# A change to a kernel

A Trainium2 kernel in raw Bass. Each change is traced through the code before it is run; then its result is given, and at the end why.

## The inputs

From the reference program:

~~~python
kernel_name = 'mk_metaformer_d2_conv_nchw128_r2_4f5443'
~~~

The reference program's inputs, by name, type and shape:

~~~text
x: float32 [16, 64, 36, 100]
L0_conv_w_d: float32 [64, 64, 1, 9]
L0_conv_w_u: float32 [64, 64, 1, 9]
L0_conv_w_r: float32 [64, 64, 9, 1]
L0_conv_w_l: float32 [64, 64, 9, 1]
L0_ffn_gate_w: float32 [32, 64]
L0_ffn_gate_b: float32 [32]
L0_ffn_weight1: float32 [32, 65, 256]
L0_ffn_weight2: float32 [32, 257, 64]
L1_conv_w_d: float32 [64, 64, 1, 9]
L1_conv_w_u: float32 [64, 64, 1, 9]
L1_conv_w_r: float32 [64, 64, 9, 1]
L1_conv_w_l: float32 [64, 64, 9, 1]
L1_ffn_W: float32 [64, 64]
L1_ffn_V: float32 [64, 64]
L1_ffn_gamma: float32 [64]
L1_ffn_beta: float32 [64]
~~~

## The kernel

This version passes the check below. Parts that the changes do not touch are left out, as marked.

~~~python
import concourse.bass as bass
from concourse import mybir
from contextlib import ExitStack
B, C, H, W = 16, 64, 36, 100
HB = B // 2
S = H * W
HP, WP = H // 2, W // 2
SLOT = S // 2
HALF = (HB + 1) * SLOT
KT = 9
OFFS = (0, -2, -1, 1, 2)
NO = len(OFFS)
# ... lines 13 to 19 stand in the diff
TC = 120
NTC = S // TC
EDGE = 1
SPLIT_TAPS = 2 * 2 * NO * 128
SPLIT_LINES = 4 * HB * (WP + 2 * EDGE)
# ... lines 25 to 31 left out
def metaformer(nc, x, conv_w, gate_w, gate_b, weight1, weight2, rnn_w, rnn_v, gamma, beta, out, t_dram, x1_dram, x2_dram):
# ... lines 33 to 35 left out
    ds = bass.ds
    with ExitStack() as ctx:
        def sb(name, shape):
            return ctx.enter_context(nc.sbuf_tensor(name, shape, fp32))
        def sem(name):
            return ctx.enter_context(nc.semaphore(name))
        img = sb("img", [128, 2 * HALF])
# ... lines 43 to 56 stand in the diff
        pooled = pooled_bns[0:D1, :]
        bns = pooled_bns[:, 0:NG * 2 * NCH * 6]
        ident = sb("ident", [128, 128])
        centre = sb("centre", [128, 128])
        average = sq[:, 0:128]
        gate_lhg = sb("gate_lhg", [128, 2 * 128])
        gate = gate_lhg[:, :]
# ... lines 64 to 70 stand in the diff
        wbd = sb("wbd", [128, 128])
        gb = sb("gb", [64, 2])
        bnm = sb("bnm", [128, 16])
        fold = sb("fold", [128, 128])
        warm = sb("warm", [1, 1])
        idle = ctx.enter_context(nc.sbuf_tensor("idle", [128, 512], mybir.dt.bfloat16))
        eps = sb("eps", [128, 5])
        ones = sb("ones", [1, B])
        PS = [ctx.enter_context(nc.psum_tensor(f"ps{i}", [128, 512], fp32)) for i in range(8)]
        def half(buf, h):
            return buf[h * 64:(h + 1) * 64]
# ... lines 82 to 90 left out
        stage = [xl[:, 5952 + j * SEG * HB:5952 + (j + 1) * SEG * HB].rearrange("p (t b) -> p t b", b=HB) for j in range(2)]
        swap = [xl[0:64, LEFT + h * HB * WP:LEFT + (h + 1) * HB * WP].rearrange("p (b j) -> p b j", b=HB) for h in range(2)]
        column = [xl[:, LEFT + (2 * WP + h * HP) * HB:LEFT + (2 * WP + (h + 1) * HP) * HB].rearrange("p (b j) -> p b j", b=HB) for h in range(2)]
        taps_part = [split[:, p * 2 * NO * 128:(p + 1) * 2 * NO * 128] for p in range(2)]
        def split_line(h, part):
            n = HB * (WP + 2 * EDGE)
            a = SPLIT_TAPS + (2 * h + part) * n
            return split[:, a:a + n].rearrange("p (b j) -> p b j", b=HB)
# ... lines 99 to 105 stand in the diff
            b, a = (3, e - 28) if e < 31 else (5, 0)
            return slots[0:D1, 1, b, 16 * C + a * HID:16 * C + (a + 1) * HID]
        def w2_at(c, e):
            return slots[:, 1, 1 + 2 * (2 * c + e // 16), (e % 16) * C:(e % 16 + 1) * C]
# ... lines 110 to 115 left out
        setup_dma, consts, gate_t, gate_ready = sem("setup_dma"), sem("consts"), sem("gate_t"), sem("gate_ready")
        centre_ready, pick_ready, spread_ready = sem("centre_ready"), sem("pick_ready"), sem("spread_ready")
        wdma, wtr, wcp, taps_ready = ([sem(f"{n}{l}") for l in range(2)] for n in ("wdma", "wtr", "wcp", "taps_ready"))
        class Norm:
            def __init__(self, n):
                self.loaded = [sem(f"ln{n}_loaded{r}") for r in range(RING)]
                if n > 0:
                    self.stored = [sem(f"ln{n}_stored{r}") for r in range(RING)]
                    self.summed = sem(f"ln{n}_summed")
                    self.mixed = sem(f"ln{n}_mixed")
                if n in (1, 3):
                    self.copied = sem(f"ln{n}_copied")
                    self.taken = sem(f"ln{n}_taken")
                self.centred = sem(f"ln{n}_centred")
                self.squared = sem(f"ln{n}_squared")
                self.var = sem(f"ln{n}_var")
# ... lines 132 to 139 stand in the diff
        state = [[sem(f"state{l}_{h}") for h in range(2)] for l in range(2)]
        hi = [[sem(f"hi{l}_{h}") for h in range(2)] for l in range(2)]
        lo = [[sem(f"lo{l}_{h}") for h in range(2)] for l in range(2)]
        taps_hi, taps_lo = ([sem(f"{n}{l}") for l in range(2)] for n in ("taps_hi", "taps_lo"))
        conv = [[sem(f"conv{l}_{h}") for h in range(2)] for l in range(2)]
        relaid = [[sem(f"relaid{l}_{h}") for h in range(2)] for l in range(2)]
        put_back = [[sem(f"put_back{l}_{h}") for h in range(2)] for l in range(2)]
        top_max, top_found, exp_done, replaced, inverse, kept_top, prob_ready = (
            sem(n) for n in ("top_max", "top_found", "exp_done", "replaced", "inverse", "kept_top", "prob_ready"))
        prob_saved = sem("prob_saved")
# ... lines 150 to 157 stand in the diff
        pool_done = sem("pool_done")
        passed = sem("passed")
        step_mm, step_y, seg_done, x2_in, added, out_st = (
            sem(n) for n in ("step_mm", "step_y", "seg_done", "x2_in", "added", "out_st"))
        staged, filled = sem("staged"), sem("filled")
        SPREAD = (PS[4], PS[7])
# ... lines 164 to 178 left out
        SIDE = (LOW, HIGH)
        FIRST_SLOT = (0, 1)
# ... lines 181 to 199 left out
        SRC = [nat(x), nat(x), nat(t_dram), nat(x1_dram)]
        DST = [None, nat(t_dram), nat(x1_dram), nat(x2_dram)]
        EPS = [EPS_C, EPS_T, EPS_C, EPS_T]
        N2 = 2 * NCH
        def index(u, k):
            g, d, v = u
            return g * N2 + (d * N2 + v * NCH + k)
# ... lines 207 to 239 left out
        def stat_rows(v, k):
            return 2 * v + k % 2, 2 * (k // 2)
        def token_pieces(k):
            a, b = k * CH, (k + 1) * CH
            if b <= SLOT:
                return [(0, 0, a, CH)]
            if a >= SLOT:
                return [(0, 1, a - SLOT, CH)]
            return [(0, 0, a, SLOT - a), (SLOT - a, 1, 0, b - SLOT)]
        def slot_tokens(z, b, a, m):
            return slots[:, z, ds(b, 1), a:a + m].rearrange("p b t -> p (b t)")
        def whole(b):
            return slots[:, :, ds(b, 1), :].rearrange("p z b t -> p z (b t)")
# ... lines 253 to 258 stand in the diff
        def sp_norm(sp, i, meanwhile=None):
            st = ln[i]
            def turn(g, final=False):
                at = [batch(i, (g, v // 2, v % 2)) for v in range(2 if final else 3)]
                if not final:
                    at = [sp.snap(b) for b in at]
                def chunk(t, n, h):
                    v, k = n // NCH, n % NCH
                    return t[h, :, ds(at[v], 1), k * CH:(k + 1) * CH].rearrange("c b t -> c (b t)")
                for n in range(N2):
                    r = n % RING
                    if DST[i] is None:
                        sp.wait_ge(st.centred, g * N2 + (n + 1))
                        own(sp)
                    else:
                        sp.wait_ge(st.summed, g * N2 + (n + 1))
                        for h in range(2):
                            sp.dma_start(chunk(DST[i], n, h), half(sums, h)[:, r * CH:(r + 1) * CH]).then_inc(st.stored[r], 16)
                    if not final or n + RING < N2:
                        for h in range(2):
                            sp.dma_start(half(ring, h)[:, r * CH:(r + 1) * CH], chunk(SRC[i], n + RING, h)
                                         ).then_inc(st.loaded[r], 16)
            for r in range(RING):
                for h in range(2):
                    sp.dma_start(half(ring, h)[:, r * CH:(r + 1) * CH],
                                 SRC[i][h, :, batch(i, (0, 0, 0)), r * CH:(r + 1) * CH]).then_inc(st.loaded[r], 16)
            with sp.Fori(0, NG - 1) as g:
                turn(g)
            turn(NG - 1, final=True)
            if meanwhile:
                meanwhile()
# ... lines 290 to 295 stand in the diff
                         weight1[e0:e0 + n].rearrange("e d h -> d e h")).then_inc(ew_dma, 16)
        def load_b2(sp, e0, n):
            sp.dma_start(b2_at(e0, n).rearrange("p (e o) -> p e o", e=n),
                         weight2[e0:e0 + n, HID:D2, :].rearrange("e p o -> p e o")).then_inc(ew_dma, 16)
        def load_w2(sp, part):
            c, e0 = part // 2, 16 * (part % 2)
            sp.dma_start(slots[:, 1, 1 + 2 * part, 0:16 * C].rearrange("p (e o) -> p e o", e=16),
                         weight2[e0:e0 + 16, c * 128:(c + 1) * 128, :].rearrange("e p o -> p e o")).then_inc(ew_dma, 16)
        def early_weights(sp):
            sp.wait_ge(ln[1].copied, NG * N2)
# ... lines 306 to 312 left out
            sp.wait_ge(prob_ready, 2 * NG)
# ... lines 314 to 321 left out
        def _(sp):
            sp.dma_start(graw[:, :], gate_w).then_inc(setup_dma, 16)
            for q in range(4):
                sp.dma_start(gbias[q * E:(q + 1) * E, :], gate_b.rearrange("(e a) -> e a", a=1)).then_inc(setup_dma, 16)
            sp_taps(sp, 0)
            sp.dma_start(wraw_r[:, 0:64], rnn_w).then_inc(rdma, 16)
# ... lines 328 to 338 stand in the diff
                sp.dma_start(x2b, nat_all(x2_dram)[:, :, ds(i * (BODY * SEG), BODY * SEG)]).then_inc(x2_in, 16)
                sp.wait_ge(added, i * BODY + (BODY + 2))
                sp.dma_start(nat_all(out.rearrange("b c h w -> b c (h w)"))[:, :, ds(i * (BODY * SEG), BODY * SEG)],
                             ob).then_inc(out_st, 16)
            sp.wait_ge(out_st, 16 * (NIT + 1))
        def stage_segment(pool, j, z, t):
            own(pool)
            pool.tensor_copy(stage[j].rearrange("p t b -> p b t"), slots[:, z, 0:HB, ds(t, SEG)]).then_inc(staged, 1)
        @block.gpsimd
        def _(pool):
# ... lines 349 to 365 left out
            alone(pool.memset(pick[:, :], 0.0))
            for h in range(2):
                alone(pool.memset(half(pick, h)[:, 126 + h:127 + h], 1.0 / C))
# ... lines 369 to 394 stand in the diff
            with pool.Fori(0, SLOT_SEGS // 2 - 1) as q:
                for j in range(2):
                    pool.wait_ge(filled, q * 2 + (j + 1))
                    stage_segment(pool, j, 0, q * (2 * SEG) + (j + 2) * SEG)
            with pool.Fori(0, SLOT_SEGS // 2) as q:
# ... lines 400 to 414 left out
        def pe_norm(pe, i, before=None, after=None, ending=None):
            st = ln[i]
            source = sums if DST[i] is not None else ring
            def phase(units):
                for n in range(NCH):
                    u, k, prev = behind(n, 0, units)
                    if u:
                        r = k % RING
                        if before:
                            for m in ((0, 1) if k == 0 else (k + 1,)):
                                if m < NCH:
                                    before(u, m)
                        if i == 0:
                            pe.wait_ge(st.loaded[r], (ring_use(u, k) + 1) * LANDED)
                        else:
                            pe.wait_ge(st.summed, index(u, k + 1))
                        if k >= RING or prev:
                            pe.wait_ge(st.kept, index(u, k - RING + 1))
                        pe.matmul(PS[r][:, 0:CH], centre[:, :], source[:, r * CH:(r + 1) * CH], start=True, stop=True
                                  ).then_inc(st.centred, 1)
                    u, k, prev = behind(n, SCALE, units)
                    if u:
                        q, p = stat_rows(u[2], k)
                        if i == 0 and k == 0 and not (prev or units[0][1]):
                            pe.wait_ge(spread_ready, 1)
                        if k == 0:
                            pe.wait_ge(st.rstd, units_before(u) * PIECES + PIECES)
                        if k >= 2 or prev:
                            pe.wait_ge(st.normed, index(u, k - 1))
                        for part in range(2):
                            last = pe.matmul(SPREAD[(u[2] * NCH + k) % 2][:, 0:CH], spread[32 * q:32 * q + 32, p * 64:p * 64 + 128],
                                             rparts[32 * q:32 * q + 32, part * CH:(part + 1) * CH],
                                             start=(part == 0), stop=(part == 1))
                        last.then_inc(st.spread, 1)
                    u, k, prev = behind(n, 2, units)
                    if u:
                        q, p = stat_rows(u[2], k)
                        c0 = 126 - 32 * (q % 2) - p
                        j = (u[2] * NCH + k) % 2
                        pe.wait_ge(st.squared, index(u, k + 1))
                        pe.matmul(PS[3][u[2] * 64:(u[2] + 1) * 64, 0:CH], pick[:, c0:c0 + 64], sq[:, j * CH:(j + 1) * CH],
                                  start=(k == 0), stop=(k == NCH - 1)).then_inc(st.var, 1)
                    u, k, prev = behind(n, SCALE + 2, units)
# ... lines 458 to 463 stand in the diff
                    acc = banks[h][:, 0:HB * WP].rearrange("p (b j) -> p b j", b=HB)
                    def products(tap_part, line_part):
                        for d in OFFS:
                            t0 = (k * NO + d + 2) * 128
                            j0, j1 = (0, WP) if abs(d) < 2 else (max(0, -d), min(WP, WP - d))
# ... lines 469 to 496 left out
        def logits(pe, u, k, prev):
# ... lines 498 to 500 left out
            if k >= 2:
                pe.wait_ge(ln[1].taken, g * NCH + (k - 1))
            pe.wait_ge(ln[1].normed, index(u, k + 1))
# ... lines 504 to 506 left out
            last.then_inc(ln[1].mixed, 1)
        def pooling(pe, g):
            for c in range(NTC + 2):
# ... lines 510 to 512 left out
                if c < NTC:
                    bank = PS[5 + c % RING]
                    if c >= RING:
                        pe.wait_ge(tt_ready[(c - RING) % 2], g * (NTC // 2) + ((c - RING) // 2 + 1))
# ... lines 517 to 521 left out
                if c >= 2:
                    m = c - 2
                    pe.wait_ge(tt_ready[m % 2], g * (NTC // 2) + (m // 2 + 1))
                    o = (m % RING) * 384
                    for v in range(2):
                        last = pe.matmul(PS[0][v * 64:(v + 1) * 64, 0:128], tt[:, o + v * 64:o + (v + 1) * 64],
                                         tt[:, o + 128 + v * 128:o + 256 + v * 128], start=(m == 0), stop=(m == NTC - 1))
                    last.then_inc(pool_mm, 1)
            pe.wait_ge(pool_kept, g + 1)
# ... lines 531 to 547 stand in the diff
                pe.wait_ge(ln[3].taken, index(u, k - 1))
            pe.wait_ge(ln[3].normed, index(u, k + 1))
            for o, z, a, m in token_pieces(k):
                last = pe.matmul(PS[5 + n % 2][:, o:o + m], wbd[:, :], slot_tokens(z, batch(3, u), a, m), start=True, stop=True)
            last.then_inc(ln[3].mixed, 1)
# ... lines 553 to 562 left out
        def _(pe):
            pe.wait_ge(consts, 1)
            pe.wait_ge(setup_dma, 80)
            pe.transpose(PS[7][0:C, 0:E], graw[:, :], ident[0:E, 0:E]).then_inc(gate_t, 1)
            pe.wait_ge(rdma, 64)
            pe.wait_ge(gate_ready, 1)
            for a in range(2):
                last = pe.transpose(PS[7][0:64, 64 + a * 64:128 + a * 64], wraw_r[:, a * 64:(a + 1) * 64], ident[0:64, 0:64])
            last.then_inc(rnn_t, 1)
            pe_taps(pe, 0)
# ... lines 573 to 579 stand in the diff
            pe.wait_ge(ew_dma, 16 * 14)
            pv = pooled[:, :].rearrange("p (b e) -> p e b", e=E)
            for e in range(E):
                for c in range(2):
                    last = pe.matmul(PS[e // 16][:, (e % 16) * 32 + c * 16:(e % 16) * 32 + (c + 1) * 16],
                                     w1_at(e)[:, c * 128:(c + 1) * 128], pv[:, e, :], start=True, stop=True)
                if e % 16 == 15:
                    last.then_inc(hid_mm, 1)
            pe_taps(pe, 1)
            eo = PS[2][0:64, :].rearrange("p (b e) -> p e b", e=E)
            for e in range(E):
                if e % 16 == 0:
                    pe.wait_ge(hid_act, e // 16 + 1)
# ... lines 593 to 595 left out
                last = pe.matmul(eo[:, e, :], b2_at(e), ones[:, 0:B], start=False, stop=True)
            last.then_inc(eo_mm, 1)
            pe.wait_ge(outt_ready, 1)
            for g in range(NG):
# ... lines 600 to 606 stand in the diff
            pe.wait_ge(bn_dve, 1)
            pe.matmul(PS[7][:, 0:1], fold[:, :], bnm[:, 0:1], start=True, stop=True).then_inc(bn_pe, 1)
            pe.wait_ge(bn_dve, 2)
            pe.matmul(PS[7][:, 2:3], fold[:, :], bnm[:, 3:4], start=True, stop=True).then_inc(bn_pe, 1)
# ... lines 611 to 650 left out
        def act_relayout(act, l):
            SWAPS = 3
            def pair_part(h, side, m, row):
                rows = img[SIDE[side][0]:SIDE[side][1], h * HALF:(h + 1) * HALF].rearrange("p (b m x) -> p b m x", m=HP, x=W)
                s0 = FIRST_SLOT[l]
# ... lines 656 to 699 left out
        def column_at(l, h, x):
            s0 = FIRST_SLOT[l]
            return cols_view(ALL, h)[:, s0:s0 + HB, :, ds(x, 1)].rearrange("p b j x -> p b (j x)")
        def act_norm(act, i, copy=False, ending=None):
            st = ln[i]
            def natural(u, k):
                r = k % RING
                if k >= RING or u[1] or u[2]:
                    act.wait_ge(st.stored[r], ring_use(u, k) * LANDED)
                    own(act)
                slot = batch(i, u) + FIRST_SLOT[i // 2]
                for h in range(2):
                    for hp in range(2):
                        rows = half(sums, h)[:, r * CH:(r + 1) * CH].rearrange("p (r j v) -> p r v j", j=WP, v=2)
                        src = cols_view(SIDE[hp], h)[:, ds(slot, 1), k * (CH_ROWS // 2):(k + 1) * (CH_ROWS // 2), :]
                        last = act.activation(rows[:, hp::2, :, :], src.rearrange("p b j (v x) -> p (b j) v x", v=2), ACT.Copy)
                last.then_inc(st.copied, 1)
            def phase(units):
                for n in range(NCH):
                    u, k, prev = behind(n, 0, units)
                    if u and copy:
                        natural(u, k)
                    u, k, prev = behind(n, 1, units)
                    if u:
                        j = (u[2] * NCH + k) % 2
                        act.wait_ge(st.centred, index(u, k + 1))
                        if k >= 2 or prev:
                            act.wait_ge(st.var, index(u, k - 1))
                        act.activation(sq[:, j * CH:(j + 1) * CH], PS[k % RING][:, 0:CH], ACT.Square).then_inc(st.squared, 1)
                        act.activation(xl[:, u[2] * S + k * CH:u[2] * S + (k + 1) * CH], PS[k % RING][:, 0:CH], ACT.Copy
                                       ).then_inc(st.kept, 1)
# ... lines 731 to 739 stand in the diff
                last = act.activation(spare[:, z, a:a + m], PS[5 + k % 2][:, o:o + m], ACT.Identity, bias=gbias[:, 0:1])
            last.then_inc(ln[1].taken, 1)
        def route(act, g):
            for k in range(NCH):
# ... lines 744 to 747 left out
            act.activation(whole(2 * g), spare, ACT.Exp, bias=stat[:, 0:1], accum_out=stat[:, 1:2]).then_inc(exp_done, 1)
# ... lines 749 to 752 left out
            act.activation(tt_pool, PS[0][:, 0:128], ACT.Copy).then_inc(pool_kept, 1)
# ... lines 754 to 759 left out
            act.wait_ge(prob_saved, g + 1)
            own(act)
        def sums_stored(eng, g):
            for r in range(RING):
                eng.wait_ge(ln[1].stored[r], g * (LANDED * N2 // RING) + LANDED * N2 // RING)
            own(eng)
        def take_transposed(eng, g, c, move):
            eng.wait_ge(transposed, g * NTC + (c + 1))
            if c >= RING:
                eng.wait_ge(pool_mm, g * NTC + (c - RING + 1))
            move(tt[:, (c % RING) * 384:(c % RING + 1) * 384], PS[5 + c % RING][0:TC, 0:384]).then_inc(tt_ready[c % 2], 1)
        @block.scalar
        def _(act):
# ... lines 773 to 779 stand in the diff
            for j in range(2):
# ... lines 781 to 791 stand in the diff
            act.wait_ge(rnn_ready, 1)
            act.activation(warm[:, :], ones[0:1, 0:1], ACT.Sigmoid)
            with act.Fori(0, NIT) as i:
# ... lines 795 to 819 left out
        def dve_norm(dve, i, later=None, ending=None):
            st = ln[i]
            def total(u, k):
                r = k % RING
                dve.wait_ge(st.loaded[r], (ring_use(u, k) + 1) * LANDED)
                if i == 2:
                    if k >= RING or u[1] or u[2]:
                        dve.wait_ge(st.stored[r], ring_use(u, k) * LANDED)
                    dve.wait_ge(st.mixed, index(u, k + 1))
                    add = PS[5 + (u[2] * NCH + k) % 2][:, 0:CH]
                else:
                    dve.wait_ge(st.copied, index(u, k + 1))
                    add = sums[:, r * CH:(r + 1) * CH]
                dve.tensor_tensor(sums[:, r * CH:(r + 1) * CH], add, ring[:, r * CH:(r + 1) * CH], ALU.add).then_inc(st.summed, 1)
            def scale(u, k, at):
                c0 = u[2] * S + k * CH
                xc, rs = xl[:, c0:c0 + CH], SPREAD[(u[2] * NCH + k) % 2][:, 0:CH]
                dve.wait_ge(st.spread, index(u, k + 1))
                if i in (0, 2):
                    for h in range(2):
                        for wp in range(2):
                            dst = rows_view(SIDE[wp], h)[:, ds(at, 1), k * CH_ROWS:(k + 1) * CH_ROWS, :]
                            parity = (lambda t: half(t, h).rearrange("p (r j e) -> p r j e", j=WP, e=2)[:, :, :, wp])
                            last = dve.tensor_tensor(dst.rearrange("p b r j -> p (b r) j"), parity(xc), parity(rs), ALU.mult)
                elif i == 1:
                    last = dve.tensor_tensor(xc, xc, rs, ALU.mult)
                else:
                    for o, z, a, c in token_pieces(k):
                        last = dve.tensor_tensor(slot_tokens(z, batch(i, u), a, c), xc[:, o:o + c], rs[:, o:o + c], ALU.mult)
                last.then_inc(st.normed, 1)
            def phase(units):
# ... lines 851 to 855 left out
                for n in range(NCH):
# ... lines 857 to 861 left out
                    if v:
                        w0, w1 = CH * piece // PIECES, CH * (piece + 1) // PIECES
                        done = units_before(v) * PIECES + (piece + 1)
                        r0, high, low = half(rstd, v[2])[:, w0:w1], half(rparts, v[2])[:, w0:w1], half(rparts, v[2])[:, CH + w0:CH + w1]
                        dve.wait_ge(st.std, units_before(v) + 1)
                        dve.reciprocal(r0, r0).then_inc(st.inverse, 1)
# ... lines 868 to 873 left out
                    if v:
                        dve.wait_ge(st.inverse, done)
                        own(dve)
                        dve.tensor_copy(high, r0).then_inc(st.high, 1)
                    u, k, _ = behind(n, SCALE + 3, units)
                    if u and later:
                        later(u, k)
                    if v:
                        dve.wait_ge(st.high, done)
# ... lines 883 to 888 stand in the diff
            dve.max(top8[:, :], spare).then_inc(top_max, 1)
            dve.wait_ge(top_max, g + 1)
            dve.tensor_scalar(stat[:, 0:1], top8[:, 0:1], -1.0, None, ALU.mult).then_inc(top_found, 1)
            other = slots[:, :, 1, :]
            dve.match_replace(other, top8[:, :], spare, GONE).then_inc(replaced, 1)
            dve.wait_ge(exp_done, g + 1)
            own(dve)
            dve.reciprocal(stat[:, 2:3], stat[:, 1:2]).then_inc(inverse, 1)
            dve.wait_ge(replaced, g + 1)
            own(dve)
            def keep_top(z):
                dve.scalar_tensor_tensor(out=spare[:, z], in0=other[:, z], scalar=GONE / 2, in1=whole(2 * g)[:, z],
                                         op0=ALU.is_lt, op1=ALU.mult).then_inc(kept_top, 1)
            def scale(z):
                dve.wait_ge(kept_top, g * 2 + (z + 1))
                if z == 0:
                    dve.wait_ge(inverse, g + 1)
                own(dve)
                dve.tensor_scalar(spare[:, z], spare[:, z], stat[:, 2:3], None, ALU.mult).then_inc(prob_ready, 1)
# ... lines 908 to 921 left out
        def row_at(l, h, r):
            s0 = FIRST_SLOT[l]
# ... lines 924 to 970 left out
        def bn_take(dve, u, k):
            g, d, v = u
            dve.wait_ge(ln[3].mixed, index(u, k + 1))
# ... lines 974 to 976 left out
        def _(dve):
            dve.wait_ge(consts, 1)
            dve.tensor_tensor(centre[:, :], ident[:, :], average[:, :], ALU.subtract).then_inc(centre_ready, 1)
            dve.wait_ge(gate_t, 1)
            for v in range(2):
                for h in range(2):
                    c0 = v * 128 + v * 64 + h * E
                    last = dve.tensor_copy(half(gate, h)[:, c0:c0 + E], PS[7][0:C, 0:E])
            last.then_inc(gate_ready, 1)
            dve.wait_ge(rnn_t, 1)
            for h in range(2):
# ... lines 988 to 1008 stand in the diff
                ins.then_inc(bn_step, 1)
                dve.wait_ge(bn_step, n)
            dve.wait_ge(ln[3].taken, NG * N2)
# ... lines 1012 to 1014 left out
            dve.scalar_tensor_tensor(out=bnm[:, 3:4], in0=bnm[:, 2:3], scalar=bnm[:, 2:3], in1=bnm[:, 1:2],
                                     op0=ALU.mult, op1=ALU.add).then_inc(bn_dve, 1)
# ... lines 1017 to 1021 left out
            dve.tensor_scalar(wrow, wraw_r[:, 0:64], bnm[0:64, 6:7], None, ALU.mult).then_inc(bn_dve, 1)
# ... lines 1023 to 1032 left out
            with dve.Fori(0, NIT) as i:
                dve.wait_ge(x2_in, i * 16 + 16)
                dve.wait_ge(out_st, i * 16 + 16)
                for s in range(BODY):
                    dve.wait_ge(seg_done, i * BODY + (s + 2))
                    dve.tensor_tensor(ob[:, :, s * SEG:(s + 1) * SEG], x2b[:, :, s * SEG:(s + 1) * SEG], yb[0:64, s % 2, :, :],
                                      ALU.add).then_inc(added, 1)
# ... lines 1040 to 1062 left out
~~~

## The check

Each version is built for the chip and then run in the instruction-level simulator with its race detector on. The run must end, and the outputs must be finite and agree with the reference within bounds. A version can fail by a data race, a semaphore race, a deadlock, NaN or inf, wrong values, a read of memory that it has not written, or a refusal by the build. The simulator fills memory that was never written with NaN and refuses most reads of bytes that still belong to an earlier tile.

## Change 1, to the kernel above

~~~diff
--- before.py
+++ after.py
@@ -13,7 +13,9 @@
 CH_ROWS = 4
 CH = CH_ROWS * W
 NCH = H // CH_ROWS
+UNIT = 2 * CH
 RING = 3
+SQUARES = 8
 LANDED = 2 * 16
 E, D1, HID, D2, TOPK = 32, C + 1, 256, 257, 8
 NG = 4
@@ -43,14 +45,16 @@
         with nc.sbuf_tensor("split", [128, SPLIT_TAPS + SPLIT_LINES], fp32r) as split:
             pass
         xl = sb("xl", [128, 2 * S])
-        ring = sb("ring", [128, RING * CH])
+        ring = sb("ring", [128, RING * UNIT])
         sq = sb("sq", [128, 2 * CH])
-        sums = sb("sums", [128, RING * CH])
+        sums = sb("sums", [128, RING * UNIT])
         rparts = ctx.enter_context(nc.sbuf_tensor("rparts", [128, 2 * CH], fp32r))
-        rstd = sb("rstd", [128, CH])
+        rstd = sb("rstd", [128, 2 * CH])
         pick = sb("pick", [128, 254])
         spread = ctx.enter_context(nc.sbuf_tensor("spread", [128, 5 * 128], fp32r))
         taps = sb("taps", [128, 4 * NO * 128])
+        spread32 = sb("spread32", [128, 5 * 128])
+        squares = [xl[:, j * CH:(j + 1) * CH] for j in range(SQUARES)]
         tt = sums[0:TC, 0:RING * 384]
         tt_pool = sq[:, 0:128]
         pooled_bns = sb("pooled_bns", [128, B * E])
@@ -64,7 +68,7 @@
         gbias = sb("gbias", [128, 1])
         top8 = sb("top8", [128, TOPK])
         stat = sb("stat", [128, 8])
-        lhg = gate_lhg[:, :]
+        lhw = gate_lhg[:, :]
         graw = sb("graw", [E, C])
         vt = sb("vt", [65, 64])
         wraw_r = sb("wraw_r", [64, 128])
@@ -99,7 +103,6 @@
         def line_pairs(h, part, a=0, b=WP):
             return split_line(h, part)[:, :, EDGE + a:EDGE + b]
         slots = img[:, :].rearrange("p (z b t) -> p z b t", z=2, b=HB + 1)
-        lh = slots[:, 0, 1, 0:2 * NG * 128]
         def w1_at(e):
             if e < 28:
                 return slots[0:D1, 0, 1 + 2 * (e // 7), (e % 7) * HID:(e % 7 + 1) * HID]
@@ -132,8 +135,9 @@
                 self.kept = sem(f"ln{n}_kept")
                 self.std = sem(f"ln{n}_std")
                 self.inverse = sem(f"ln{n}_inverse")
-                self.high = sem(f"ln{n}_high")
-                self.rstd = sem(f"ln{n}_rstd")
+                if n in (1, 3):
+                    self.high = sem(f"ln{n}_high")
+                    self.rstd = sem(f"ln{n}_rstd")
                 self.spread = sem(f"ln{n}_spread")
                 self.normed = sem(f"ln{n}_normed")
         ln = [Norm(i) for i in range(4)]
@@ -150,8 +154,8 @@
         transposed, pool_mm, pool_kept, pool_tr, pool_read = (
             sem(n) for n in ("transposed", "pool_mm", "pool_kept", "pool_tr", "pool_read"))
         tt_ready = [sem(f"tt_ready{j}") for j in range(2)]
-        ew_dma, hid_mm, hid_act, eo_mm, outt_ready, lh_zero, lh_tr, lh_ready, lhg_ready = (
-            sem(n) for n in ("ew_dma", "hid_mm", "hid_act", "eo_mm", "outt_ready", "lh_zero", "lh_tr", "lh_ready", "lhg_ready"))
+        ew_dma, hid_mm, hid_act, eo_mm, outt_ready, lh_tr, lh_ready = (
+            sem(n) for n in ("ew_dma", "hid_mm", "hid_act", "eo_mm", "outt_ready", "lh_tr", "lh_ready"))
         rdma, rnn_t, rnn_w_ready, bn_pe, bn_dve, bn_step, rnn_ready = (
             sem(n) for n in ("rdma", "rnn_t", "rnn_w_ready", "bn_pe", "bn_dve", "bn_step", "rnn_ready"))
         bn_std = sem("bn_std")
@@ -253,6 +257,24 @@
         spare = slots[:, :, HB, :]
         def own(eng):
             eng.sem_inc(passed, 1)
+        UNITS = NG * NCH
+        LAG = NCH + 3
+        XC = {0: (0, 1, 2, 4), 2: (0, 1, 2)}
+        VAR, MIX, SPREAD32 = 3, (4, 5), (6, 7)
+        def group_of(i, n):
+            g, k = n // NCH, n % NCH
+            return (g if i == 0 else NG - 1 - g), k
+        def unit_of(buf, r):
+            return buf[:, r * UNIT:(r + 1) * UNIT]
+        def parity_of(t, wp):
+            return t.rearrange("p (r j e) -> p r j e", j=WP, e=2)[:, :, :, wp]
+        def rows_of(i, n, h):
+            g, k = group_of(i, n)
+            s0 = FIRST_SLOT[i // 2] + 2 * g
+            rows = img[:, h * HALF:(h + 1) * HALF].rearrange("p (b x) -> p b x", b=HB + 1)
+            return rows[:, s0:s0 + 2, k * CH // 2:(k + 1) * CH // 2]
+        def pair(t):
+            return t.rearrange("p (v x) -> p v x", v=2)
         NIT = S // (BODY * SEG)
         SLOT_SEGS = SLOT // SEG
         block = ctx.enter_context(nc.Block())
@@ -290,6 +312,28 @@
             if DST[i] is not None:
                 for r in range(RING):
                     sp.wait_ge(st.stored[r], LANDED * NG * (N2 // RING))
+        def sp_row_norm(sp, i):
+            st = ln[i]
+            def tokens(t, n, h):
+                g, k = group_of(i, n)
+                return t[h, :, 2 * g:2 * g + 2, k * CH:(k + 1) * CH]
+            def load(n):
+                for h in range(2):
+                    sp.dma_start(pair(half(unit_of(ring, n % RING), h)), tokens(SRC[i], n, h)).then_inc(st.loaded[n % RING], 16)
+            for n in range(RING):
+                load(n)
+            for n in range(UNITS):
+                if DST[i] is None:
+                    sp.wait_ge(st.centred, 2 * n + 2)
+                else:
+                    sp.wait_ge(st.summed, 2 * n + 2)
+                    for h in range(2):
+                        sp.dma_start(tokens(DST[i], n, h), pair(half(unit_of(sums, n % RING), h))).then_inc(st.stored[n % RING], 16)
+                if n + RING < UNITS:
+                    load(n + RING)
+            if DST[i] is not None:
+                for r in range(RING):
+                    sp.wait_ge(st.stored[r], LANDED * UNITS // RING)
         def load_w1(sp, e0, n):
             slot = slots[0:D1, 0, 1 + 2 * (e0 // 7), 0:n * HID] if e0 < 28 else slots[0:D1, 1, 3 if n > 1 else 5, 16 * C:16 * C + n * HID]
             sp.dma_start(slot.rearrange("p (e h) -> p e h", e=n),
@@ -328,11 +372,11 @@
             sp.dma_start(wraw_r[:, 64:128], rnn_v).then_inc(rdma, 16)
             sp.dma_start(gb[:, 0:1], gamma.rearrange("(e a) -> e a", a=1)).then_inc(rdma, 16)
             sp.dma_start(gb[:, 1:2], beta.rearrange("(e a) -> e a", a=1)).then_inc(rdma, 16)
-            sp_norm(sp, 0)
+            sp_row_norm(sp, 0)
             sp_norm(sp, 1, meanwhile=lambda: early_weights(sp))
             sp.wait_ge(pool_read, NG)
             sp_taps(sp, 1)
-            sp_norm(sp, 2)
+            sp_row_norm(sp, 2)
             sp_norm(sp, 3)
             sp.wait_ge(rnn_ready, 1)
             with sp.Fori(0, NIT) as i:
@@ -369,26 +413,18 @@
             ones_at = sums[:, 0:5 * 128]
             alone(pool.memset(ones_at, 0.0))
             pool.sem_inc(pick_ready, 1)
-            for v in range(2):
-                for k in range(NCH):
+            for q in range(4):
+                for p in range(0, 10, 2):
                     for h in range(2):
-                        q, p = stat_rows(v, k)
                         part = ones_at[:, p * 64 + h * 64:p * 64 + (h + 1) * 64]
                         alone(pool.affine_select(out=part, in_=part, compare_op=ALU.not_equal, fill=1.0, base=-(32 * q + p + h),
                                                  pattern=[[0, 64]], channel_multiplier=1))
-            pool.tensor_copy(spread[:, :], ones_at).then_inc(spread_ready, 1)
+            pool.tensor_copy(spread[:, :], ones_at)
+            pool.tensor_copy(spread32[:, :], ones_at).then_inc(spread_ready, 1)
             with pool.Fori(0, NG) as g:
                 pool.wait_ge(prob_ready, g * 2 + 2)
                 own(pool)
                 pool.tensor_copy(whole(2 * g), spare).then_inc(prob_saved, 1)
-            pool.wait_ge(eo_mm, 1)
-            pool.memset(lh, 0.0).then_inc(lh_zero, 1)
-            pool.wait_ge(lh_ready, 1)
-            pool.tensor_copy(lhg[:, :], lh[:, (NG - 1) * 256:NG * 256]).then_inc(lhg_ready, 1)
-            with pool.Fori(0, NG - 1) as g:
-                pool.wait_ge(ln[2].summed, g * N2 + N2)
-                own(pool)
-                pool.tensor_copy(lhg[:, :], lh[:, ds(g * -256 + (NG - 2) * 256, 256)]).then_inc(lhg_ready, 1)
             pool.wait_ge(rnn_ready, 1)
             for j in range(2):
                 stage_segment(pool, j, 0, j * SEG)
@@ -458,6 +494,71 @@
                     if u and after:
                         after(u, k, prev)
             pipeline(pe, i, phase, ending)
+        def pe_row_norm(pe, i):
+            st = ln[i]
+            def mix(n):
+                g, k = group_of(i, n)
+                for v in range(2):
+                    if n:
+                        pe.wait_ge(st.summed, 2 * n + v - 1)
+                    for h in range(2):
+                        q = 2 * v + h
+                        for o, z, a, m in token_pieces(k):
+                            last = pe.matmul(PS[MIX[v]][h * 64:(h + 1) * 64, o:o + m], lhw[32 * q:32 * q + 32, g * 64:(g + 1) * 64],
+                                             slots[32 * q:32 * q + 32, z, 2 * g, a:a + m], start=True, stop=True)
+                    last.then_inc(st.mixed, 1)
+            def spread_out(n):
+                g, k = n // NCH, n % NCH
+                p = 2 * (k // 2)
+                if k == 0:
+                    pe.wait_ge(st.inverse, g + 1)
+                for h in range(2):
+                    q = 2 * (k % 2) + h
+                    if n:
+                        pe.wait_ge(st.normed, 2 * n + h - 1)
+                    pe.matmul(PS[SPREAD32[h]][:, 0:CH], spread32[32 * q:32 * q + 32, p * 64:p * 64 + 128],
+                              rstd[32 * q:32 * q + 32, (g % 2) * CH:(g % 2 + 1) * CH], start=True, stop=True).then_inc(st.spread, 1)
+            def take_mean(n):
+                if DST[i] is None:
+                    pe.wait_ge(st.loaded[n % RING], (n // RING + 1) * LANDED)
+                else:
+                    pe.wait_ge(st.summed, 2 * n + 2)
+                source = unit_of(ring if DST[i] is None else sums, n % RING)
+                for h in range(2):
+                    j = 2 * n + h
+                    if j >= len(XC[i]):
+                        pe.wait_ge(st.kept, j - len(XC[i]) + 1)
+                    for wp in range(2):
+                        last = pe.matmul(PS[XC[i][j % len(XC[i])]][wp * 64:(wp + 1) * 64, 0:CH].rearrange("p (r j) -> p r j", j=WP),
+                                         half(centre, h)[:, h * 64:(h + 1) * 64], parity_of(half(source, h), wp), start=True, stop=True)
+                    last.then_inc(st.centred, 1)
+            def variances(n):
+                g, k = n // NCH, n % NCH
+                if k % 2 == 0 and k < NCH - 1:
+                    return
+                pe.wait_ge(st.squared, 2 * n + 2)
+                if k == 1 and g:
+                    pe.wait_ge(st.std, g)
+                for m in ((n - 1, n) if k % 2 else (n,)):
+                    km = m % NCH
+                    c0 = 126 - 2 * (km // 2)
+                    for h in range(2):
+                        q = 2 * (km % 2) + h
+                        pe.matmul(PS[VAR][32 * q:32 * q + 32, 0:CH], pick[:, c0:c0 + 32], squares[(2 * m + h) % SQUARES],
+                                  start=(km < 2), stop=(km >= NCH - 2)).then_inc(st.var, 1)
+            if i == 2:
+                pe.wait_ge(lh_ready, 1)
+                pe.wait_ge(prob_saved, NG)
+                mix(0)
+            for n in range(UNITS + LAG):
+                if n >= LAG:
+                    spread_out(n - LAG)
+                if i == 2 and n + 1 < UNITS:
+                    mix(n + 1)
+                if n < UNITS:
+                    take_mean(n)
+                if 0 < n <= UNITS:
+                    variances(n - 1)
         def pe_rows(pe, l, k):
             def step(s, banks):
                 for h in range(2):
@@ -531,17 +632,6 @@
             own(pe)
             pe.transpose(PS[1][:, 0:128], tt_pool, ident[:, :]).then_inc(pool_tr, 1)
             pe.wait_ge(pool_read, g + 1)
-        def mixture(pe, u, k):
-            g, d, v = u
-            n = v * NCH + k
-            if n == 0:
-                pe.wait_ge(lhg_ready, g + (d + 1))
-            if n >= 2:
-                pe.wait_ge(ln[2].summed, index(u, k - 1))
-            for o, z, a, m in token_pieces(k):
-                last = pe.matmul(PS[5 + n % 2][:, o:o + m], lhg[:, (1 - v) * 128:(2 - v) * 128],
-                                 slot_tokens(z, g * -2 + (HB - 2 - 2 * d), a, m), start=True, stop=True)
-            last.then_inc(ln[2].mixed, 1)
         def rnn_input(pe, u, k, prev):
             n = u[2] * NCH + k
             if k >= 2 or prev:
@@ -573,7 +663,8 @@
             pe.wait_ge(wcp[0], 6)
             pe.wait_ge(centre_ready, 1)
             pe.wait_ge(pick_ready, 1)
-            pe_norm(pe, 0)
+            pe.wait_ge(spread_ready, 1)
+            pe_row_norm(pe, 0)
             pe_layer(pe, 0)
             pe.wait_ge(gate_ready, 1)
             pe_norm(pe, 1, after=lambda *at: logits(pe, *at), ending=lambda g: pooling(pe, g))
@@ -600,7 +691,7 @@
                 last = pe.transpose(PS[3][:, g * 64:(g + 1) * 64], outt[:, g * 128:(g + 1) * 128], ident[0:64, 0:64])
             last.then_inc(lh_tr, 1)
             pe.wait_ge(wcp[1], 6)
-            pe_norm(pe, 2, before=lambda u, k: mixture(pe, u, k))
+            pe_row_norm(pe, 2)
             pe_layer(pe, 1)
             pe.wait_ge(rnn_w_ready, 1)
             pe_norm(pe, 3, after=lambda *at: rnn_input(pe, *at))
@@ -731,9 +822,28 @@
                     u, k, prev = behind(n, 3, units)
                     if u and k == NCH - 1:
                         act.wait_ge(st.var, index(u, NCH))
-                        act.activation(half(rstd, u[2]), half(PS[3], u[2])[:, 0:CH], ACT.Sqrt, bias=half(eps, u[2])[:, i:i + 1]
+                        act.activation(half(rstd, u[2])[:, 0:CH], half(PS[3], u[2])[:, 0:CH], ACT.Sqrt, bias=half(eps, u[2])[:, i:i + 1]
                                        ).then_inc(st.std, 1)
             pipeline(act, i, phase, ending)
+        def act_row_norm(act, i):
+            st = ln[i]
+            for n in range(UNITS + 2):
+                if n < UNITS:
+                    for h in range(2):
+                        j = 2 * n + h
+                        xc = PS[XC[i][j % len(XC[i])]][:, 0:CH]
+                        act.wait_ge(st.centred, j + 1)
+                        if j >= SQUARES:
+                            act.wait_ge(st.var, j - SQUARES + 1)
+                        act.activation(squares[j % SQUARES], xc, ACT.Square).then_inc(st.squared, 1)
+                        act.activation(rows_of(i, n, h), pair(xc), ACT.Copy).then_inc(st.kept, 1)
+                m = n - 2
+                if m >= 0 and m % NCH == NCH - 1:
+                    g = m // NCH
+                    act.wait_ge(st.var, 2 * m + 2)
+                    if g >= 2:
+                        act.wait_ge(st.spread, 2 * NCH * (g - 1))
+                    act.activation(rstd[:, (g % 2) * CH:(g % 2 + 1) * CH], PS[VAR][:, 0:CH], ACT.Sqrt, bias=eps[:, i:i + 1]).then_inc(st.std, 1)
         def take_logits(act, g, k):
             act.wait_ge(ln[1].mixed, g * NCH + (k + 1))
             for o, z, a, m in token_pieces(k):
@@ -773,7 +883,7 @@
             act.wait_ge(setup_dma, 80)
             act.wait_ge(consts, 1)
             act.wait_ge(taps_ready[0], 1)
-            act_norm(act, 0)
+            act_row_norm(act, 0)
             split_taps(act, 0)
             act_layer(act, 0)
             act_norm(act, 1, copy=True, ending=lambda g: route(act, g))
@@ -781,11 +891,11 @@
                 act.wait_ge(hid_mm, j + 1)
                 act.activation(hidden[:, j * 512:(j + 1) * 512], PS[j][:, :], ACT.Gelu).then_inc(hid_act, 1)
             act.wait_ge(taps_ready[1], 1)
-            act_norm(act, 2)
+            act_row_norm(act, 2)
             split_taps(act, 1)
             act_layer(act, 1)
             for r in range(RING):
-                act.wait_ge(ln[2].stored[r], LANDED * NG * (N2 // RING))
+                act.wait_ge(ln[2].stored[r], LANDED * UNITS // RING)
             act_norm(act, 3, copy=True)
             act.wait_ge(bn_pe, 2)
             act.activation(bnm[0:64, 4:5], PS[7][0:64, 2:3], ACT.Sqrt, bias=eps[0:64, 4:5]).then_inc(bn_std, 1)
@@ -883,6 +993,35 @@
                         own(dve)
                         dve.tensor_tensor(low, r0, high, ALU.subtract).then_inc(st.rstd, 1)
             pipeline(dve, i, phase, ending)
+        def dve_row_norm(dve, i):
+            st = ln[i]
+            def total(n):
+                r = n % RING
+                dve.wait_ge(st.loaded[r], (n // RING + 1) * LANDED)
+                if n >= RING:
+                    dve.wait_ge(st.stored[r], n // RING * LANDED)
+                    dve.wait_ge(st.centred, 2 * (n - RING) + 2)
+                for v in range(2):
+                    dve.wait_ge(st.mixed, 2 * n + v + 1)
+                    dve.tensor_tensor(unit_of(sums, r)[:, v * CH:(v + 1) * CH], PS[MIX[v]][:, 0:CH],
+                                      unit_of(ring, r)[:, v * CH:(v + 1) * CH], ALU.add).then_inc(st.summed, 1)
+            def scale(n):
+                for h in range(2):
+                    dve.wait_ge(st.spread, 2 * n + h + 1)
+                    rows = rows_of(i, n, h)
+                    dve.wait_ge(st.kept, 2 * n + h + 1)
+                    dve.tensor_tensor(rows, rows, pair(PS[SPREAD32[h]][:, 0:CH]), ALU.mult).then_inc(st.normed, 1)
+            def invert(g):
+                r0 = rstd[:, (g % 2) * CH:(g % 2 + 1) * CH]
+                dve.wait_ge(st.std, g + 1)
+                dve.reciprocal(r0, r0).then_inc(st.inverse, 1)
+            for n in range(UNITS + LAG):
+                if i == 2 and n < UNITS:
+                    total(n)
+                if n >= LAG:
+                    scale(n - LAG)
+                if 3 <= n < UNITS + 3 and n % NCH == 2:
+                    invert(n // NCH - 1)
         def dve_route(dve, g):
             dve.wait_ge(ln[1].taken, g * NCH + NCH)
             own(dve)
@@ -988,21 +1127,15 @@
                 dve.tensor_copy(half(wbd, h)[:, h * 64:(h + 1) * 64], PS[7][0:64, 64:128])
             dve.tensor_copy(vt[0:64, :], PS[7][0:64, 128:192]).then_inc(rnn_w_ready, 1)
             dve_taps(dve, 0)
-            dve_norm(dve, 0)
+            dve_row_norm(dve, 0)
             dve_layer(dve, 0)
             dve_norm(dve, 1, ending=lambda g: dve_route(dve, g))
             dve_taps(dve, 1)
             dve.wait_ge(eo_mm, 1)
             dve.tensor_copy(outt, PS[2][0:64, :]).then_inc(outt_ready, 1)
-            dve.wait_ge(lh_zero, 1)
             dve.wait_ge(lh_tr, 1)
-            for g in range(NG):
-                for v in range(2):
-                    for h in range(2):
-                        p, c0 = v * 64 + h * E, (2 * g + v) * 128 + h * 64
-                        last = dve.tensor_copy(lh[p:p + E, c0:c0 + 64], PS[3][p:p + E, g * 64:(g + 1) * 64])
-            last.then_inc(lh_ready, 1)
-            dve_norm(dve, 2)
+            dve.tensor_copy(lhw, PS[3][:, 0:NG * 64]).then_inc(lh_ready, 1)
+            dve_row_norm(dve, 2)
             dve_layer(dve, 1)
             dve_norm(dve, 3, later=lambda u, k: bn_take(dve, u, k))
             def link(ins, n):
~~~

### Trace

1. Hunks in order.
   - Constants `UNIT = 800` and `SQUARES = 8`.
   - `ring` and `sums` grow to 2400 words, `rstd` to 800. `spread32` is new, and `squares` are eight 400-word views of `xl`.
   - `lhg` becomes `lhw`; `lh`, `lh_zero` and `lhg_ready` go.
   - `high`/`rstd` semaphores exist only for norms 1 and 3.
   - New helpers: `group_of`, `rows_of`, `pair`.
   - `sp_row_norm`: ring DMAs. Pool: `spread32` is written, the `lh` block goes.
   - `pe_row_norm`: banks 0,1,2,4 or 0,1,2 (XC), 3 (VAR), 4,5 (MIX), 6,7 (SPREAD32).
   - `act_row_norm`, `dve_row_norm`; the `ln[2].stored` wait changes; `lhw` is filled by one copy.

2. Space, in bytes per partition. img 129600, xl 28800, ring 9600, sq 3200, sums 9600, rparts 3200, rstd 3200, pick 1016, spread 2560, taps 10240, spread32 2560, pooled_bns 2048 give 205624. ident, centre and gate_lhg add 2048: 207672. gbias, top8, stat 68; graw, vt, wraw_r, wbd 1536; gb, bnm, fold, warm, idle, eps, ones 1696: 210972. The Trainium skill's SBUF page gives about 208 KiB usable, 212992. Rounding small tensors to 32 bytes adds about 100. `split` (16896) is released before `xl`. About 1.9 KiB stays free, unless a left-out line allocates more.

3. Does the mean matmul have matching shapes? `parity_of(half(source, h), wp)` takes 800 columns to [64, 8, 50]; the output is 400 columns viewed the same way. `half(centre, h)[:, h*64:(h+1)*64]` is one diagonal block. Out partitions are wp*64, bank by j. `pair(xc)` is [128, 2, 200]; `rows_of` is two slots × 200 (4 rows × 50). Last k=8: 1600 to 1800, exactly SLOT. They agree.

4. Statistics rows. `c0 = 126 - 2*(km//2)` with M=32 puts half wp in row 32q + 2(k//2) + wp, q = 2(k%2)+h. `spread32` at p = 2(k//2) holds ones at row 32q+p+wp for columns p*64+wp*64; p=8 ends at 640, the width. All five p and four q are filled. Start flags: even k uses quadrants 0,1, started at k=0 and stopped at 8; odd k uses quadrants 2,3, started at 1 and stopped at 7. Could one start clear the other's bits? The Trainium skill's PSUM page makes the zero region bank × written quadrant, so no. M=32 writes every row the Sqrt reads; zero rows become sqrt(eps).

5. Squares ring. j=8 waits `var` ≥ 1; unit 0's increments come from `variances(1)` at PE step 2. In the middle, j=36 (n=18) waits 29, unit 14's first, issued by PE step 16 at the latest. PE step n waits `kept` j-2 with three banks, which needs ACT only through unit n-1, whose squares need units up to n-5. No cycle. Increments follow unit then h, so `var` = 2m+h+1 holds across the deferred pairs.

6. VAR reuse. Group 1's start is in `variances(10)` at PE step 11, behind `std` ≥ 1. ACT does that Sqrt at step 10 after unit 10, waiting `var` 18, issued at PE step 9. Group 2's Sqrt waits `spread` ≥ 18, group 0 done at PE step 20; ACT reaches it at step 28. Reachable.

7. DVE timeline. `invert` runs at n = 11, 20, 29, 38 for groups 0 to 3; n=2 is excluded. `scale(0)` at n=12 waits `spread` 1 from PE step 12, which waits `inverse` 1. `total(12)`, ahead of it, needs mix(12) from PE step 11, ahead of `spread_out(0)`. Last: `scale(35)` at n=47. `normed` guards are 2n+h-1: n=1, h=0 needs 1, the previous read of bank 6. Correct.

8. MIX guard: unit n, v waits `summed` 2n+v-1, the previous read of bank 4+v. Bank 4 gets row tiles q=0 and 1 with nothing between; is that a collision? h=0 writes partitions 0-63, h=1 writes 64-127. The skill's measured collision between row tiles is in one bank × quadrant, and these quadrants are disjoint. Its quoted vendor sentence is broader, so some doubt remains. The two XC matmuls in one bank share a row tile, and the two spread matmuls use different banks.

9. Mixture operands. Gate columns `v*64 + h*E` place probabilities at 32(2v+h), as q reads. `PS[3][:, g*64...]` held the same partitions for the old `lh` blocks, so `lhw` carries the weights without zeros. Old v=0 used block 1 with the descending odd batch; new v runs ascending with DMA batches 2g, 2g+1. Both select one batch.

10. Is a probability slot overwritten early? Group g reads slot 2g and writes 2g+1, 2g+2. Descending, group 2 writes slot 6 only after `centred` of unit 9; PE's program order and unit 9's `summed` put group 3's mixes earlier. Slot 8 is `spare`, but PE waits `prob_saved` NG before any of this. Expert weights in slot 7 were consumed before `lh_tr`.

11. In-place img rows: ACT Copy raises `kept`; DVE waits `kept` 2n+h+1, then multiplies. XC bank reuse waits `kept`, behind the Square on the same strict-FIFO engine.

12. DMA counts. Each r gets 12 stores × 32 = 384 = `LANDED * UNITS // RING`, in SP and ACT alike. `total(3)` waits `stored` 32, the first use's two halves, plus `centred` 2 for PE's read. Ring reload follows `summed` 2n+2, or `centred` 2n+2 in norm 0. Norm 2's first sum waits `loaded`, behind SP's waits on all norm 1 stores and on `pool_read`, so the wider `sums` is free.

13. Removed waits. PE now waits `spread_ready` up front, covering both pool copies since each Q7 core takes them in order; both only read `ones_at`. The dropped `lh_zero` has no memset to guard. `lhw` overwrites `gate` after `lh_tr`, behind the logits on PE. VAR writes to bank 3 follow `lh_ready`. `normed`, `summed` and `centred` still total 72, 18 per group, so the left-out layer waits keep their counts if they use these.

14. `squares` occupies part of `xl` that the old norm also wrote. ACT's last `var` 72 wait precedes `split_taps`, so PE has finished reading. Norms 1 and 3 still use the first 400 columns of `rstd`, with `high`/`rstd` semaphores present for them.

15. Forecast: no printed access lacks an order, and no wait is out of reach. The riskiest new access is ACT writing slot 6 where group 3's probabilities lay; `act.wait_ge(st.centred, j + 1)` closes it. Left are the tight space sum, row tiles sharing a MIX bank, and unseen layer lines. A pass is expected.

Verdict before the run: it passes the check (chance of passing: 80 in 100).

### Result

The version passed the check. It also gave the right result on a Trainium2 chip.

## Why change 1 passed

A near version deadlocked:

~~~text
DeadlockException: Deadlock detected!
simulate(): machine quiescent with 6 timeline(s) still parked — deadlock:
  The program has branches, so an instruction said to be still to come may never run.
  Core 0: DVE is stuck at I-8227 (Reciprocal, kernel.py:1018): ln0_std (Sem122) is 4 and must be >= 5. Everything found on this core that adds to it has run; ACT I-5208 (Activation, kernel.py:847) is the last in program order.
  Core 0: PE is stuck at I-2025 (RegisterMove, just before kernel.py:571): taps_lo0 (Sem196) is 0 and must be >= 1. DVE I-8250 (TensorTensor, kernel.py:1102) would add 1, but comes 17 instructions after I-8227, where DVE is stuck.
[cut]
~~~

From that version to this one:

~~~diff
--- before.py
+++ after.py
@@ -414,8 +414,7 @@
             alone(pool.memset(ones_at, 0.0))
             pool.sem_inc(pick_ready, 1)
-            for v in range(2):
-                for k in range(NCH):
+            for q in range(4):
+                for p in range(0, 10, 2):
                     for h in range(2):
-                        q, p = stat_rows(v, k)
                         part = ones_at[:, p * 64 + h * 64:p * 64 + (h + 1) * 64]
                         alone(pool.affine_select(out=part, in_=part, compare_op=ALU.not_equal, fill=1.0, base=-(32 * q + p + h),
@@ -1022,5 +1021,5 @@
                 if n >= LAG:
                     scale(n - LAG)
-                if n >= 3 and n % NCH == 2:
+                if 3 <= n < UNITS + 3 and n % NCH == 2:
                     invert(n // NCH - 1)
         def dve_route(dve, g):
~~~

The place that could most easily break is the tail of `dve_row_norm`. `for n in range(UNITS + LAG)` runs n = 0 to 47, with UNITS = 4 · 9 = 36 and LAG = 12. The values with `n % NCH == 2` and n ≥ 3 are 11, 20, 29, 38 and also 47. `act_row_norm` raises `st.std` once for each m = 8, 17, 26, 35, so four times.

`3 <= n < UNITS + 3` stops the inversions at n = 38, which is `invert(3)` waiting for 4. It excludes n = 47, which would call `invert(4)`.

The near version had only `n >= 3 and n % NCH == 2`. At n = 47 its `dve.wait_ge(st.std, g + 1)` asked for 5. The message shows exactly that: a `Reciprocal`, I-8227, with `ln0_std` at 4 and needing 5, and ACT I-5208 as the last in program order to add to it. PE then waits for `taps_lo0`, whose increment, I-8250, comes 17 instructions after the stuck one, so PE is a consequence. The other hunk, in the pool's fill loop, plays no part in this wait: `stat_rows` gives p = 8 only for q = 0 and 2, while `spread_out` at k = 8 also reads q = 1, so the near version would by the code have read zeros there; the deadlock came first and no run shows it.

The deciding rule, that a wait above the sum of all increments is never met, follows from the code and is confirmed by the message.

The trace in hindsight. The forecast was right. Step 7 covers the place of the deadlock, and step 4 ("All five p and four q are filled") the other hunk: step 7 lists `n = 11, 20, 29, 38`, the four inversions that match four `std` increments. It names only n = 2 as excluded and does not say that 47 also leaves remainder 2, which is the trip the upper bound removes. 

Step 9 leans on the left-out `batch`; steps 2 and 13 leave room for left-out allocations and layer waits. The pass settles the space sum, the batch order and the layer counts for this build. The doubt in step 8, two row tiles in one MIX bank on disjoint quadrants, is not settled by the simulator; the chip run gave the right result, though it does not prove the accesses overlapped in time.

To carry over. When a software-pipelined loop is extended by a lag and a stage fires on `n % period`, list every firing trip up to the end of the tail. Compare the largest wait value with the producer's total increments.
